# A change to a kernel

A Trainium2 kernel in raw Bass. Each change is traced through the code before it is run; then its result is given, and at the end why.

## The inputs

From the reference program:

~~~python
kernel_name = 'mk_vit_tower_cls_d4_tok_img1024_r4_e944b1'
~~~

The reference program's inputs, by name, type and shape:

~~~text
x: float32 [8, 256, 256, 1]
cls_tok: float32 [1, 1, 256]
L0_tok_Wa: float32 [1024, 1]
L0_tok_ba: float32 [1]
L0_tok_Wd1: float32 [3072, 3]
L0_tok_bd1: float32 [3]
L0_tok_Wd2: float32 [12288, 3]
L0_tok_bd2: float32 [3]
L0_tok_Wd3: float32 [49152, 3]
L0_tok_bd3: float32 [3]
L0_attn_Wk: float32 [64, 256]
L0_attn_Wv: float32 [64, 256]
L0_attn_Wq: float32 [64, 256]
L0_attn_Wg: float32 [1, 256]
L0_attn_bg: float32 [1]
L0_attn_Wo: float32 [256, 64]
L0_ffn_norm_scale: float32 [256]
L0_ffn_w_router: float32 [8, 256]
L0_ffn_w_up: float32 [8, 1024, 256]
L0_ffn_w_down: float32 [8, 256, 512]
L1_attn_Wq_down: float32 [256, 1024]
L1_attn_Wk_down: float32 [256, 1024]
L1_attn_Wv_down: float32 [256, 1024]
L1_attn_Wq_up_c: float32 [64, 8]
L1_attn_Wq_up_e: float32 [64, 8]
L1_attn_Wk_up_c: float32 [64, 8]
L1_attn_Wk_up_e: float32 [64, 8]
L1_attn_Wv_up: float32 [64, 16]
L1_attn_Wc: float32 [256, 256]
L1_ffn_w_router: float32 [16, 256]
L1_ffn_gate_up_proj: float32 [16, 256, 1024]
L1_ffn_down_proj: float32 [16, 512, 256]
L1_ffn_w_gate: float32 [512, 256]
L1_ffn_w_up: float32 [512, 256]
L1_ffn_w_down: float32 [256, 512]
L2_attn_Win_f: float32 [1024, 256]
L2_attn_convw_f: float32 [512, 4]
L2_attn_convb_f: float32 [512]
L2_attn_Wx_f: float32 [80, 512]
L2_attn_Wdt_f: float32 [512, 16]
L2_attn_bdt_f: float32 [512]
L2_attn_Alog_f: float32 [512, 32]
L2_attn_Dp_f: float32 [512]
L2_attn_Wout_f: float32 [256, 512]
L2_attn_ln_g_f: float32 [256]
L2_attn_ln_b_f: float32 [256]
L2_attn_Win_b: float32 [1024, 256]
L2_attn_convw_b: float32 [512, 4]
L2_attn_convb_b: float32 [512]
L2_attn_Wx_b: float32 [80, 512]
L2_attn_Wdt_b: float32 [512, 16]
L2_attn_bdt_b: float32 [512]
L2_attn_Alog_b: float32 [512, 32]
L2_attn_Dp_b: float32 [512]
L2_attn_Wout_b: float32 [256, 512]
L2_attn_ln_g_b: float32 [256]
L2_attn_ln_b_b: float32 [256]
L2_attn_Wfuse: float32 [256, 512]
L2_attn_bfuse: float32 [256]
L2_ffn_gate_w: float32 [8, 256]
L2_ffn_down_w: float32 [8, 64, 256]
L2_ffn_down_b: float32 [8, 64]
L2_ffn_up_w: float32 [8, 256, 64]
L2_ffn_up_b: float32 [8, 256]
L3_attn_W_Q: float32 [256, 256]
L3_attn_W_K: float32 [256, 256]
L3_attn_W_V: float32 [256, 256]
L3_attn_W_K_prime: float32 [256, 256]
L3_attn_W_O: float32 [256, 256]
L3_attn_alpha: float32 []
L3_ffn_router_w: float32 [32, 256]
L3_ffn_router_b: float32 [32]
L3_ffn_weights1: float32 [32, 256, 64]
L3_ffn_bias1: float32 [32, 64]
L3_ffn_weights2: float32 [32, 64, 256]
L3_ffn_bias2: float32 [32, 256]
~~~

## The kernel

This version passes the check below. Parts that the changes do not touch are left out, as marked.

~~~python
from contextlib import ExitStack
import numpy as np
import concourse.bass as bass
from concourse import mybir
F32 = mybir.dt.float32
BF16 = mybir.dt.bfloat16
U32 = mybir.dt.uint32
ALU = mybir.AluOpType
ACT = mybir.ActivationFunctionType
AX = mybir.AxisListType.X
P = 128
B = 8
# ... lines 13 to 19 left out
class Turn:
    def __init__(self, i, per, credit=0):
        self.i, self.per, self.credit = i, per, credit
    def __call__(self, n):
        return self.i * self.per + (n + self.credit)
def signal(nc, ctx, name):
    return ctx.enter_context(nc.semaphore(name))
class Link:
    def __init__(self, eng, sem):
        self.eng, self.sem, self.i, self.per, self.k, self.done = eng, sem, None, 0, 0, 0
    def __call__(self, ins):
        ins.then_inc(self.sem, 1)
        self.k += 1
        at = self.done + self.k
        self.eng.wait_ge(self.sem, at if self.i is None else self.i * self.per + at)
# ... lines 35 to 69 left out
def section_tokens(nc, k, img, wa, wd, tok_b):
    rows = [IMG >> l for l in range(4)]
    cols = [8 >> l for l in range(4)]
    BB = 2
    G = 32
    with ExitStack() as ctx:
        sb = lambda name, shape: ctx.enter_context(nc.sbuf_tensor("tok_" + name, shape, F32))
        pix = sb("pix", [P, BB, cols[0], rows[0]])
        lo = sb("lo", [P, BB, cols[1], rows[0]])
        hi = sb("hi", [P, BB, cols[1], rows[0]])
# ... lines 80 to 97 left out
        with nc.Block() as block:
            @block.sync
            def _(sp):
                sp.dma_start(pix[:], img).then_inc(img_in, 16)
                for g in range(4):
                    for l in (1, 2, 3):
                        sp.dma_start(w[l][G * g:G * g + G], wd[l]).then_inc(w_in, 16)
                    sp.dma_start(wca[G * g:G * g + G], wa).then_inc(w_in, 16)
                sp.dma_start(bias[:], tok_b.partition_broadcast(P)).then_inc(w_in, 16)
# ... lines 107 to 118 left out
            def _(act):
                act.wait_ge(logits, 1)
                nc.scalar.activation(ex[:], lg[:], ACT.Exp).then_inc(exped, 1)
            @block.vector
            def _(dve):
# ... lines 124 to 133 left out
                for l in (1, 2, 3):
                    R, N = cols[l], rows[l]
                    L, Hh = lo[:, :, 0:R, 0:2 * N], hi[:, :, 0:R, 0:2 * N]
# ... lines 137 to 149 left out
                dve.wait_ge(w_in, 16 * 17)
                for j, l in enumerate((3, 2, 1)):
                    n = 3 * cols[l] * rows[l]
                    for bb in range(BB):
                        for s in range(3):
                            at = j * 6 + bb * 3 + s
# ... lines 156 to 173 left out
                nc.vector.tensor_tensor(lg3, lg3, mx[:].unsqueeze(2).broadcast_to([P, 6, 3]), ALU.subtract).then_inc(logits, 1)
# ... lines 175 to 181 left out
                for bb in range(BB):
                    nc.vector.tensor_scalar_mul(low[3][:, bb], low[3][:, bb], ex[:, 18 + bb:19 + bb])
                    for j, l in enumerate((3, 2, 1)):
                        for s in range(3):
                            at = j * 6 + bb * 3 + s
                            last = nc.vector.tensor_scalar_mul(det[l][:, bb, s], det[l][:, bb, s], ex[:, at:at + 1])
                link(last)
                for l in (3, 2, 1):
                    R, N = cols[l], rows[l]
# ... lines 191 to 199 left out
                    for bb in range(BB):
                        L, Hh = lo[:, bb, 0:R, 0:2 * N], hi[:, bb, 0:R, 0:2 * N]
# ... lines 202 to 209 left out
def layer_norm(nc, k, block, after=None):
# ... lines 211 to 235 left out
    def scalar(act):
# ... lines 237 to 242 left out
        def root(i):
# ... lines 244 to 248 left out
            nc.scalar.activation(rstd[:], rstd[:], ACT.Exp, scale=-0.5).then_inc(k.ln_std, 1)
# ... lines 250 to 254 left out
    def vector(dve, use=None):
        def center(i):
            dve.wait_ge(k.ln_mean, i + 1)
            nc.vector.tensor_tensor(k.x[:, :, i, :], k.h[:, :, i, :], ps[:, 0, 0:T].unsqueeze(1).broadcast_to([P, C, T]), ALU.subtract).then_inc(k.ln_cent, 1)
        def normalize(i):
            dve.wait_ge(k.ln_std, i + 1)
            nc.vector.tensor_tensor(k.x[:, :, i, :], k.x[:, :, i, :], rstd[:].unsqueeze(1).broadcast_to([P, C, T]), ALU.mult).then_inc(k.ln_free, 1)
# ... lines 262 to 271 left out
def section_memory(nc, k, wqv, wk, wg, bg, wo):
# ... lines 273 to 276 left out
    with ExitStack() as ctx:
        sb = lambda name, shape: ctx.enter_context(nc.sbuf_tensor("mem_" + name, shape, F32))
# ... lines 279 to 295 left out
        with nc.Block() as block:
            @block.sync
            def _(sp):
                for dst, src in ((w_g[:], wg), (nbg[:], bg.partition_broadcast(P)), (w_qv[:], wqv), (w_k[:], wk), (w_o[:], wo)):
                    sp.dma_start(dst, src).then_inc(s["w_in"], 16)
# ... lines 301 to 310 left out
            def _(pe):
                def gate_row(i):
                    if i == 0:
                        pe.wait_ge(s["w_ready"], 1)
# ... lines 315 to 368 left out
                pe.wait_ge(s["w_in"], 16 * 5)
# ... lines 370 to 382 left out
            def _(act):
# ... lines 384 to 395 left out
                def decay(i):
                    act.wait_ge(s["cols"], i + 1)
                    nc.scalar.activation(dec[:, i % 2, :], dec[:, i % 2, :], ACT.Exp).then_inc(s["decays"], 1)
                def take_reads(i):
# ... lines 400 to 402 left out
                    nc.scalar.mul(reads[:], p_r[0:M, 0:T], SC).then_inc(s["reads_out"], 1)
                ln_scalar(act)
                act.wait_ge(s["w_ready"], 1)
                act.wait_ge(s["z_done"], 1)
                nc.scalar.activation(gate[:], p_z[0:B, 0:T], ACT.Exp, bias=nbg[0:B, :], scale=-1.0).then_inc(s["exp_gate"], 1)
# ... lines 408 to 419 left out
            def _(dve):
                link = Link(dve, k.dve_link)
                def columns(i):
                    dve.wait_ge(s["spread"], i + 1)
                    nc.vector.tensor_scalar(dec[:, i % 2, 0:T], p_c[:, 0:T], ccol[:, 0, i:i + 1], 0.0, ALU.subtract, ALU.min)
                    nc.vector.tensor_scalar(dec[:, i % 2, T:S3], p_c[:, P:T], ccol[:, 1, i:i + 1], 0.0, ALU.subtract, ALU.min).then_inc(s["cols"], 1)
# ... lines 426 to 438 left out
                dve.wait_ge(s["w_in"], 16 * 5)
                nc.vector.tensor_copy(w_gd[:, :, 0:B * B:B + 1], w_g[:].unsqueeze(2).broadcast_to([P, C, B]))
                nc.vector.tensor_scalar_mul(nbg[:], nbg[:], -1.0).then_inc(s["w_ready"], 1)
# ... lines 442 to 501 left out
def section_attention(nc, k, tag, causal, scale, con, w_q, w_k, w_v, w_o, fold=None, rope=None, w_k2=None, alpha=None):
# ... lines 503 to 506 left out
    with ExitStack() as ctx:
        sb = lambda name, shape, dt=F32: ctx.enter_context(nc.sbuf_tensor(tag + "_" + name, shape, dt))
# ... lines 509 to 524 left out
        maskb, eyeb = sb("maskb", [P, 2, 3 * P], BF16), sb("eyeb", [P, P], BF16)
# ... lines 526 to 553 left out
        with nc.Block() as block:
            @block.sync
            def _(sp):
                ld = lambda dst, src: sp.dma_start(dst, src).then_inc(s["w_in"], 16)
# ... lines 558 to 576 left out
            def _(pool):
                def last_token(i):
# ... lines 579 to 581 left out
                    nc.gpsimd.tensor_copy(xl[:, i % 2], k.x[:, :, i, T - 1:T].broadcast_to([P, C, HEADS])).then_inc(s["xl_in"], 1)
                def last_value(i):
# ... lines 584 to 586 left out
                    nc.gpsimd.tensor_tensor(vlb[:, i % 2, :, :, 0:DH], vr[:, i % 2].rearrange("p (g j d) -> p g j d", j=J4, d=DH),
                                            eye16.rearrange("p (g j) -> p g j", j=J4).unsqueeze(3).broadcast_to([HEADS, G, J4, DH]), ALU.mult).then_inc(s["vl_in"], 1)
# ... lines 589 to 613 left out
            def _(pe):
# ... lines 615 to 625 left out
                pe.wait_ge(s["w_in"], 16 * n_in)
# ... lines 627 to 661 left out
                def scores(u, a, jp):
# ... lines 663 to 677 left out
                    for t in range(2):
                        for o in range(2):
                            if row:
                                j = 2 * jp + o
                                r = slice(32 * j, 32 * j + 32)
                                at, w = (t * P, (t + 1) * P) if causal else (t * 256, 256)
                                ins1 = nc.tensor.matmul(dst1[:, o, at:at + w], q[r, b1, t * P:t * P + P], kk[r, b1, a, 0:w], start=not causal, stop=not causal or t == 1)
                        for o in range(2):
                            if col:
                                j = 2 * (1 - jp) + o
                                r = slice(32 * j, 32 * j + 32)
                                at, q0 = (t * 256, t * P) if causal else (t * 256, 0)
# ... lines 690 to 758 left out
                def last_out(i):
# ... lines 760 to 879 left out
            def _(dve):
# ... lines 881 to 887 left out
                for v in range(2):
                    nc.vector.tensor_copy(vlb[:, v, :, :, DH:32], eye16.rearrange("p (g j) -> p g j", j=J4).unsqueeze(3).broadcast_to([HEADS, G, J4, 32 - DH]))
                ins = nc.vector.tensor_copy(eyeb[:], k.ident[:])
                dve.wait_ge(s["w_in"], 16 * n_in)
# ... lines 892 to 922 left out
                def row_maxima(u, a, jp):
                    done(dve, "s1", u, a, jp)
                    src = bank("s1", u, a, jp)
                    js = slice(2 * jp, 2 * jp + 2)
                    if causal:
                        if u >= 2:
                            read_out(dve, "m", u - 2)
                        nc.vector.tensor_reduce(mp[:, u % 2, 0, js, MR], src[:, :, 0:P], AX, ALU.max)
                        ins = nc.vector.tensor_reduce(mp[:, u % 2, 1, js, MR], src[:, :, P:3 * P], AX, ALU.max)
                    else:
                        ins = nc.vector.tensor_reduce(mxr[:, a, js, :], src.rearrange("p o (t s) -> p o t s", t=2), AX, ALU.max)
# ... lines 934 to 983 left out
                def take_last_out(i):
                    done(dve, "lo", i)
                    released(nc.vector.tensor_tensor(lm[:, :, :, 0:DH], bank("lo", i)[0:HEADS, 0, 0:D].rearrange("p (g j d) -> p g j d", j=J4, d=DH),
                                                     eye16.rearrange("p (g j) -> p g j", j=J4).unsqueeze(3).broadcast_to([HEADS, G, J4, DH]), ALU.mult), "lo", i)
# ... lines 988 to 1019 left out
DI, NS_, RK, KC = 512, 32, 16, 4
DJ = DI // P
NQ_ = 8
QN = NS_ // NQ_
TU = T + KC - 1
def section_mamba(nc, k, con, dirs, bfuse):
    UN = 2 * B
    L = T - 1
    with ExitStack() as ctx:
        sb = lambda name, shape, dt=F32: ctx.enter_context(nc.sbuf_tensor("ssm_" + name, shape, dt))
        ps = lambda name, shape: ctx.enter_context(nc.psum_tensor("ssm_" + name, shape, F32))
        w_in, w_x = sb("win", [P, C, 2 * DI]), sb("wx", [P, DJ, 2 * NS_ + RK])
        w_dt = sb("wdt", [2 * NS_ + RK, DI])
        w_out, w_fu = sb("wout", [P, 2, DJ, D]), sb("wfu", [P, C, D])
        w_mid, skip = sb("wmid", [P, 2, DJ]), sb("skip", [P, 2, DJ, P])
        cols = sb("cols", [P, 2, DJ, KC + 3])
# ... lines 1036 to 1042 stand in the diff
        rank = sb("rank", [2 * NS_ + RK, T])
        cb = sb("cb", [P, NS_, L])
        eyeb = sb("eyeb", [3 * NS_, NS_], BF16)
        da = sb("da", [P, 2, NQ_, L])
        hs = sb("hs", [P, 2, NQ_, L])
        hc = sb("hc", [P, 2, NQ_, L])
        bc_l = sb("bcl", [P, 2, 2, NS_])
        h_l = sb("hl", [P, 2, DJ, NS_])
        da_l, t_l = sb("dal", [P, DJ, NS_]), sb("tl", [P, DJ, NS_])
        y_l = sb("yl", [P, 2, DJ])
        e1, e2 = sb("e1", [P, DJ, T]), sb("e2", [P, DJ, T])
# ... lines 1054 to 1068 stand in the diff
                body(2 * m + 1, 1, 0, 0, 0)
                body(2 * m + 2, 0, 0, 0, 0)
            body(B - 1, 1, 0, 0, 1)
            body(B, 0, 1, 0, 1)
            with eng.Fori(0, B // 2 - 1) as m:
                body(2 * m + (B + 1), 1, 1, 1, 1)
                body(2 * m + (B + 2), 0, 1, 1, 1)
            body(UN - 1, 1, 1, 1, None)
        def per_unit(eng, sem, u, per):
            n = [0]
            def link(ins):
                n[0] += 1
                assert n[0] <= per
                ins.then_inc(sem, 1)
                eng.wait_ge(sem, u * per + n[0])
            return link
        with nc.Block() as block:
            @block.sync
            def _(sp):
                f, b = dirs
# ... lines 1089 to 1096 stand in the diff
                for dst, src in ((w_in[:], b["win"]), (w_x[:], b["wx"]), (w_dt[2 * NS_:], b["wdt"])):
                    sp.dma_start(dst, src).then_inc(s["in_back"], 16)
                sp.wait_ge(s["f_done"], B)
                sp.dma_start(w_fu[:], b["wfu"]).then_inc(s["out_back"], 16)
            @block.gpsimd
            def _(pool):
                pool.wait_ge(k.ln_free, B + 1)
                pool.sem_inc(s["hc_done"], 4)
                def take(u, d):
                    dst = k.xb[:, :, 0:T] if d == 0 else k.xb[:, :, T - 1::-1]
                    nc.gpsimd.tensor_copy(dst, k.x[:, :, bass.ds(image(u, d), 1), :].rearrange("p c o t -> p c (o t)")).then_inc(s["x_in"], 1)
                def lead(v):
                    nc.gpsimd.memset(e2[:, :, 0:3], 0.0)
                    nc.gpsimd.memset(dt2[:, v, :, 0:2], 0.0)
                    nc.gpsimd.memset(dtu2[:, v, :, 0:1], 0.0).then_inc(s["lead"], 1)
                def taps(u, v, pair):
                    link = per_unit(pool, s["conv_link"], u * 2 + pair, KC - 1)
                    pool.wait_ge(s["proj_free"], Turn(u, 8, 2)(2 * pair + 2))
                    j = slice(2 * pair, 2 * pair + 2)
                    for src in (e2[:, j], dt2[:, v, j], dtu2[:, v, j]):
                        link(nc.gpsimd.tensor_tensor(e1[:, j], e1[:, j], src, ALU.add))
                def cut(u, m):
# ... lines 1119 to 1135 stand in the diff
                    link = per_unit(pool, s["last_link"], u, 4)
                    nc.gpsimd.tensor_tensor(y_l[:, 1, :], uc2[:, v, :, L], cols[:, d, :, KC + 2], ALU.mult)
                    over_j = lambda ap: ap.unsqueeze(1).broadcast_to([P, DJ, NS_])
                    link(nc.gpsimd.tensor_tensor(t_l[:], dtu2[:, v, :, L:T].broadcast_to([P, DJ, NS_]), over_j(bc_l[:, v, 0]), ALU.mult))
                    pool.wait_ge(s["decay_l"], u + 1)
                    settle(pool, k)
                    link(nc.gpsimd.tensor_tensor(h_l[:, v], h_l[:, v], da_l[:], ALU.mult))
                    link(nc.gpsimd.tensor_tensor(t_l[:], t_l[:], h_l[:, v], ALU.add))
                    nc.gpsimd.tensor_tensor(t_l[:], t_l[:], over_j(bc_l[:, v, 1]), ALU.mult).then_inc(s["sum_l"], 1)
                def last_gate(u, v):
                    pool.wait_ge(s["y_last"], u + 1)
                    settle(pool, k)
                    nc.gpsimd.tensor_tensor(y_l[:, 0, :], y_l[:, 0, :], y_l[:, 1, :], ALU.add).then_inc(s["last_link"], 1)
                    pool.wait_ge(s["last_link"], u * 4 + 4)
                    settle(pool, k)
                    nc.gpsimd.tensor_tensor(zs2[:, v, :, L], zs2[:, v, :, L], y_l[:, 0, :], ALU.mult).then_inc(s["z_last"], 1)
                def body(u, v, d, before, after):
                    scanned, summed, c_free = Turn(u, SUB, 4), Turn(u, NCH, 2), Turn(u, NS_, 2)
                    for n in range(NCH):
# ... lines 1155 to 1157 left out
                        for half in range(2):
                            part_ = slice(4 * half, 4 * half + 4)
# ... lines 1160 to 1162 left out
                            settle(pool, k)
                            if (n, half) == (4, 1) and before is not None:
                                last_gate(u - 1, 1 - v)
                            nc.gpsimd.tensor_copy(h_l[:, v, j, q * NQ_ + 4 * half:q * NQ_ + 4 * half + 4], hs[:, n % 2, part_, L - 1])
                            nc.gpsimd.tensor_tensor(hc[:, n % 2, part_], hs[:, n % 2, part_], cb[:, q * NQ_ + 4 * half:q * NQ_ + 4 * half + 4, :], ALU.mult).then_inc(s["hc_done"], 1)
                        if before is not None:
                            if n == 0:
                                last_rate(u - 1, 1 - v, before)
# ... lines 1171 to 1179 stand in the diff
                            if n == 2:
                                pool.wait_ge(s["dt_set"], Turn(u, DJ)(DJ))
                                settle(pool, k)
                                lead(1 - v)
                            if n in (5, 6):
                                taps(u + 1, 1 - v, n - 5)
# ... lines 1186 to 1202 stand in the diff
                last_gate(UN - 1, 1)
# ... lines 1204 to 1211 stand in the diff
                        ins = nc.tensor.matmul(pm[:, n % 2, 0:T], w_in[:, c, n * P:n * P + P], k.xb[:, c, 0:T], start=(c == 0), stop=(c == C - 1))
                    ins.then_inc(s["proj_done"], 1)
                def b_c_rank(u, v):
                    pe.wait_ge(s["proj_free"], Turn(u, 8, 2)(8))
                    pe.wait_ge(s["uc_done"], u + 1)
                    for j in range(DJ):
                        ins = nc.tensor.matmul(pm[0:2 * NS_ + RK, 0, 0:T], w_x[:, j, :], uc2[:, v, j, :], start=(j == 0), stop=(j == DJ - 1))
                    ins.then_inc(s["xd_done"], 1)
                def time_step(u, j):
                    if j == 0:
                        pe.wait_ge(s["xd_out"], u + 1)
                    r = slice(2 * NS_, 2 * NS_ + RK)
                    if j >= 2:
                        pe.wait_ge(s["dt_free"], Turn(u, DJ)(j if j == 3 else 1))
# ... lines 1226 to 1232 stand in the diff
                        ins = nc.tensor.matmul(pm[:, 0, m * NS_:m * NS_ + NS_], src[:, v, L:T].broadcast_to([3 * NS_, P]), eyeb[:], start=True, stop=True)
                    ins.then_inc(s["last_bc"], 1)
                def spread_b(u, v, p):
# ... lines 1236 to 1242 stand in the diff
                    if m % 2 == 0:
                        pe.wait_ge(s["hc_done"], Turn(u, 2 * NCH, 4)(2 * n + m // 2 + 1))
                    if m == 0 and q == 0:
                        pe.wait_ge(s["ys_done"], Turn(u, DJ, 2)(j - 1))
                    if m == 0 and q == 0:
                        nc.tensor.matmul(py[:, j % 2, 0:L], skip[:, d, j, :], uc2[:, v, j, 0:L], start=True, stop=False)
                    for o in range(2):
                        st = 2 * m + o
                        ins = nc.tensor.matmul(py[:, j % 2, 0:L], k.ident[:], hc[:, n % 2, st, :], start=False, stop=(q == QN - 1 and st == NQ_ - 1))
                    if m == 3:
                        ins.then_inc(s["y_free"], 1)
                def outward(u, v, d, m):
                    if m == 0:
                        pe.wait_ge(s["ys_done"], Turn(u, DJ, 2)(DJ))
                        pe.wait_ge(s["z_last"], u + 1)
                    c = m // 2
                    for j in (2 * (m % 2), 2 * (m % 2) + 1):
                        ins = nc.tensor.matmul(pm[:, c, 0:T], w_out[:, d, j, c * P:c * P + P], zs2[:, v, j, :], start=(j == 0), stop=(j == DJ - 1))
                    if m == 3:
                        ins.then_inc(s["o_done"], 1)
                def variance(u):
                    pe.wait_ge(s["sqd"], u + 1)
                    for c in range(C):
                        ins = nc.tensor.matmul(pm[:, 1, 0:T], k.mean[:], k.ln_sq[:, c, :], start=(c == 0), stop=(c == C - 1))
                    ins.then_inc(s["var"], 1)
                def fuse(u, c):
                    pe.wait_ge(s["normed"], u + 1)
                    for cc in range(C):
                        ins = nc.tensor.matmul(pm[:, c, 0:T], w_fu[:, cc, c * P:c * P + P], k.ln_cen[:, cc, :], start=(cc == 0), stop=(cc == C - 1))
                    if c == 0:
                        ins.then_inc(s["f_done"], 1)
                def body(u, v, d, before, after):
                    if before is not None:
                        pe.wait_ge(s["f_out"], u + 1)
                    pe.wait_ge(s["dt_free"], Turn(u, DJ)(DJ))
                    pe.wait_ge(s["last_out"], u + 1)
                    for n in range(NCH):
                        for m in range(4):
# ... lines 1281 to 1291 left out
                            if after is not None:
                                if (n, m) == (4, 0):
                                    if (after, d) == (1, 0):
                                        pe.wait_ge(s["in_back"], 16 * 3)
                                    pe.wait_ge(s["x_in"], u + 2)
                                    pe.wait_ge(s["c_free"], Turn(u, NS_, 2)(NS_))
# ... lines 1298 to 1311 left out
                                if (n, m) == (14, 2):
                                    if before is not None:
                                        pe.wait_ge(s["f_out"], u + 2)
                                    spread_last(u + 1, 1 - v)
                            if before is not None:
                                if n == 6:
                                    if m == 0:
                                        if after is not None:
                                            pe.wait_ge(s["proj_free"], Turn(u + 1, 8, 2)(DJ))
                                        else:
                                            pe.wait_ge(s["c_free"], Turn(u, NS_, 2)(NS_))
                                    outward(u - 1, 1 - v, before, m)
                                if (n, m) == (11, 1):
                                    if after is not None:
                                        pe.wait_ge(s["dt_free"], Turn(u + 1, DJ)(2))
                                    variance(u - 1)
                                if (n, m) == (12, 2):
                                    fuse(u - 1, 1)
                                if (n, m) == (13, 0):
                                    if after is not None:
                                        pe.wait_ge(s["dt_free"], Turn(u + 1, DJ)(DJ))
                                    fuse(u - 1, 0)
                    if (before, d) == (0, 1):
                        pe.wait_ge(s["out_back"], 16)
# ... lines 1336 to 1344 stand in the diff
                pe.wait_ge(s["w_ready"], 2)
                units(pe, body)
                last = UN - 1
                for n in (NCH - 2, NCH - 1):
                    for m in range(4):
                        total(last, 1, 1, n, m)
                pe.wait_ge(s["f_out"], last + 2)
                for m in range(4):
                    outward(last, 1, 1, m)
                variance(last)
                fuse(last, 1)
                fuse(last, 0)
            @block.scalar
# ... lines 1358 to 1367 stand in the diff
                    if n == 0:
                        act.wait_ge(s["lead"], u + 1)
                    act.wait_ge(s["proj_done"], Turn(u, 8)(n + 1))
                    for m, dst in enumerate((e2[:, n, 3:T], dt2[:, v, n, 2:T], dtu2[:, v, n, 1:T])):
                        nc.scalar.activation(dst, pm[:, n % 2, 0:T - (KC - 1 - m)], ACT.Copy, scale=cols[:, d, n, m:m + 1])
                    nc.scalar.activation(e1[:, n, :], pm[:, n % 2, 0:T], ACT.Identity, bias=cols[:, d, n, KC:KC + 1], scale=cols[:, d, n, KC - 1:KC]).then_inc(s["proj_free"], 1)
                def take_z(u, v):
                    for n in range(DJ):
                        act.wait_ge(s["proj_done"], Turn(u, 8)(DJ + n + 1))
                        nc.scalar.activation(zs2[:, v, n, :], pm[:, n % 2, 0:T], ACT.Silu).then_inc(s["proj_free"], 1)
                    act.wait_ge(s["conv_link"], Turn(u, 2 * (KC - 1))(2 * (KC - 1)))
                    nc.scalar.activation(uc2[:, v], e1[:], ACT.Silu).then_inc(s["uc_done"], 1)
                    act.preload_act_table_set("natural_log_exp_and_others")
                def take_rank(u):
                    act.wait_ge(s["xd_done"], u + 1)
                    nc.scalar.copy(rank[:], pm[0:2 * NS_ + RK, 0, 0:T]).then_inc(s["xd_out"], 1)
                    act.wait_ge(s["xd_out"], u + 1)
                    nc.scalar.copy(part[:, 0, :], rank[0:2 * NS_, :]).then_inc(s["part_set"], 1)
                def second(u):
                    act.wait_ge(s["part_cut"], 2 * u + 1)
                    nc.scalar.copy(part[:, 1, :], rank[0:2 * NS_, :]).then_inc(s["part_set"], 1)
                def stack(u, v):
                    act.wait_ge(s["part_cut"], 2 * u + 2)
                    for m, src in enumerate((part[:, 0], part[:, 1], rank)):
                        at = slice(m * NS_, m * NS_ + NS_)
                        nc.scalar.copy(bst2[at, v, :], src[0:NS_, :])
                        ins = nc.scalar.copy(cst2[at, v, :], src[NS_:2 * NS_, :])
                    ins.then_inc(s["stacked"], 1)
                def take_dt(u, v, d, j):
                    act.wait_ge(s["dt_done"], Turn(u, DJ)(j + 1))
                    src = pm[:, int(j == 1), 0:T]
                    nc.scalar.activation(dt2[:, v, j, :], src, ACT.Relu, bias=cols[:, d, j, KC + 1:KC + 2])
                    nc.scalar.activation(e1[:, j, :], src, ACT.Abs, bias=cols[:, d, j, KC + 1:KC + 2]).then_inc(s["dt_free"], 1)
                def soften(u, v):
                    hlink = per_unit(act, s["act_head"], u, 2)
                    act.wait_ge(s["dt_free"], Turn(u, DJ)(DJ))
                    hlink(nc.scalar.activation(e1[:], e1[:], ACT.Exp, scale=-1.0))
# ... lines 1405 to 1410 stand in the diff
                def square(u):
                    act.wait_ge(s["o_out"], u + 1)
                    nc.scalar.activation(k.ln_sq[:], k.ln_cen[:], ACT.Square).then_inc(s["sqd"], 1)
                def root(u):
                    act.wait_ge(s["var"], u + 1)
                    per_unit(act, s["act_tail"], u, 1)(nc.scalar.activation(k.ln_rstd[:], pm[:, 1, 0:T], ACT.Ln, bias=k.eps[:, 0:1]))
                    nc.scalar.activation(pm[:, 1, 0:T], k.ln_rstd[:], ACT.Exp, scale=-0.5).then_inc(s["std"], 1)
                def affine(u, d):
                    act.wait_ge(s["scaled"], u + 1)
                    for c in range(C):
                        ins = nc.scalar.activation(k.ln_cen[:, c, :], k.ln_cen[:, c, :], ACT.Identity, bias=lnc[:, d, 1, c:c + 1], scale=lnc[:, d, 0, c:c + 1])
                    ins.then_inc(s["normed"], 1)
                def decay(u, v, d, n, m, free):
                    j, q = n // QN, n % QN
                    if q == 0 and m == 0:
                        act.wait_ge(s["dt_set"], Turn(u, DJ)(j + 1))
                    if free is not None:
                        act.wait_ge(s["b_free"], free)
                    for o in range(2):
                        st = q * NQ_ + 2 * m + o
                        ins = nc.scalar.activation(da[:, n % 2, 2 * m + o, 1:L], dt2[:, v, j, 1:L], ACT.Exp, scale=a_n[:, d, j, st:st + 1])
                    ins.then_inc(s["da_done"], 1)
                def take_last(u, v):
                    act.wait_ge(s["last_bc"], u + 1)
                    nc.scalar.copy(bc_l[:, v], pm[:, 0, 0:2 * NS_].rearrange("p (m n) -> p m n", m=2)).then_inc(s["last_out"], 1)
                def decay_last(u):
                    act.wait_ge(s["rate_l"], u + 1)
                    nc.scalar.activation(da_l[:], da_l[:], ACT.Exp).then_inc(s["decay_l"], 1)
                def body(u, v, d, before, after):
                    for n in range(NCH):
# ... lines 1441 to 1450 left out
                        for m in range(4):
                            free = Turn(u, SUB, 4)(4 * (n - 1) + m + 1) if n or before is not None else None
# ... lines 1453 to 1456 left out
                            if n < QN:
                                for o in range(2):
                                    st = NQ_ * n + 2 * m + o
                                    act.wait_ge(s["c_done"], Turn(u, NS_)(st + 1))
                                    nc.scalar.copy(cb[:, st, :], pm[:, st % 2, 0:L]).then_inc(s["c_free"], 1)
                        if n == 1 and before is not None:
                            decay_last(u - 1)
                        if after is not None:
# ... lines 1465 to 1474 left out
                                take_dt(u + 1, 1 - v, after, 0)
                                take_dt(u + 1, 1 - v, after, 1)
                                second(u + 1)
                            if n == 11:
                                take_dt(u + 1, 1 - v, after, 2)
                            if n == 12:
                                take_dt(u + 1, 1 - v, after, 3)
                                soften(u + 1, 1 - v)
# ... lines 1483 to 1499 stand in the diff
                last = UN - 1
                decay_last(last)
                take_out(last)
                square(last)
                root(last)
                affine(last, 1)
            @block.vector
            def _(dve):
                ln_vector(dve)
# ... lines 1509 to 1518 stand in the diff
                for dd in range(2):
                    for j in range(DJ):
                        ins = nc.vector.tensor_scalar(skip[:, dd, j, :], k.ident[:], cols[:, dd, j, KC + 2:KC + 3], None, ALU.mult)
                ins.then_inc(s["w_ready"], 1)
                dve.sem_inc(s["b_free"], 4)
                dve.sem_inc(s["y_free"], 2)
                dve.sem_inc(s["ys_done"], 2)
                dve.sem_inc(s["f_out"], 2)
                def out_chunk(u, v, d, j):
                    dve.wait_ge(s["y_free"], Turn(u, NCH, 2)((j + 1) * QN))
                    nc.vector.tensor_tensor(zs2[:, v, j, 0:L], zs2[:, v, j, 0:L], py[:, j % 2, 0:L], ALU.mult).then_inc(s["ys_done"], 1)
                def out_last(u):
                    dve.wait_ge(s["sum_l"], u + 1)
                    nc.vector.tensor_reduce(y_l[:, 0, :], t_l[:], AX, ALU.add).then_inc(s["y_last"], 1)
                def scale(u):
                    dve.wait_ge(s["std"], u + 1)
                    nc.vector.tensor_tensor(k.ln_cen[:], k.ln_cen[:], pm[:, 1, 0:T].unsqueeze(1).broadcast_to([P, C, T]), ALU.mult).then_inc(s["scaled"], 1)
                def add(u, d):
                    dve.wait_ge(s["f_done"], u + 1)
                    for c in range(C):
                        hb = k.h[:, c, bass.ds(image(u, d), 1), :].rearrange("p o t -> p (o t)")
                        if d == 0:
                            ins = nc.vector.scalar_tensor_tensor(out=hb, in0=pm[:, c, 0:T], scalar=lnc[:, 0, 2, c:c + 1], in1=hb, op0=ALU.add, op1=ALU.add)
                        else:
                            ins = nc.vector.tensor_tensor(hb, hb, pm[:, c, T - 1::-1], ALU.add)
                    ins.then_inc(s["f_out"], 1)
                def product(u, v, p):
                    j = p // (4 * QN)
                    if p % (4 * QN) == 0:
                        dve.wait_ge(s["dt_set"], Turn(u, DJ)(j + 1))
                    b2 = pb[:, p % 4]
                    dve.wait_ge(s["b_done"], Turn(u, SUB)(p + 1))
                    nc.vector.tensor_tensor(b2, b2, dtu2[:, v, j:j + 1, 0:L].broadcast_to([P, 2, L]), ALU.mult).then_inc(s["b_set"], 1)
                def body(u, v, d, before, after):
                    for n in range(NCH):
                        q = n % QN
                        j = n // QN
                        for m in range(4):
# ... lines 1557 to 1561 left out
                            if m % 2 == 0:
                                dve.wait_ge(s["hc_done"], Turn(u, 2 * NCH, 4)(2 * n + m // 2 - 3))
                            dve.wait_ge(s["da_done"], Turn(u, SUB)(p + 1))
                            dve.wait_ge(s["b_set"], Turn(u, SUB)(p + 1))
                            two = lambda ap: ap.rearrange("p s t -> p (s t)")
                            nc.vector.tensor_tensor_scan(two(hs[:, n % 2, 2 * m:2 * m + 2, :]), two(da[:, n % 2, 2 * m:2 * m + 2, :]), two(pb[:, p % 4]), 0.0, ALU.mult, ALU.add).then_inc(s["b_free"], 1)
# ... lines 1568 to 1586 left out
def section_adapters(nc, k, w_g, w_d, b_d, w_u, b_u):
    E, BN = 8, 64
    HC = E * BN // P
    with ExitStack() as ctx:
        sb = lambda name, shape, dt=F32: ctx.enter_context(nc.sbuf_tensor("ada_" + name, shape, dt))
# ... lines 1592 to 1597 left out
        st = sb("st", [B, 4])
# ... lines 1599 to 1606 left out
        py = k.ln_ps
        s = {n: signal(nc, ctx, "ada_" + n) for n in "w_in pooled logits sm_in sm_out diag_set spread gates_set h_done h_act h_scaled y_done y_out".split()}
        ln_tensor, ln_scalar, ln_vector = layer_norm(nc, k, None)
        with nc.Block() as block:
            @block.sync
            def _(sp):
                for dst, src in ((wg[:], w_g), (wd[:], w_d), (wu[:], w_u), (bd[:], b_d), (bu[:], b_u), (iota[:], k.iota[0:E].partition_broadcast(P))):
                    sp.dma_start(dst, src).then_inc(s["w_in"], 16)
            @block.tensor
            def _(pe):
# ... lines 1617 to 1633 left out
                pe.wait_ge(s["w_in"], 16 * 6)
# ... lines 1635 to 1648 left out
            def _(act):
                ln_scalar(act)
                act.wait_ge(s["sm_in"], 1)
                nc.scalar.activation(ex[:], lg[:], ACT.Exp).then_inc(s["sm_out"], 1)
                act.wait_ge(s["w_in"], 16 * 6)
# ... lines 1654 to 1663 left out
            def _(dve):
# ... lines 1665 to 1669 left out
                def scale(i):
                    dve.wait_ge(s["h_act"], 2 * i + 2)
                    g = gcol[:, i, :].unsqueeze(2).broadcast_to([P, HC, T])
# ... lines 1673 to 1682 left out
                link(nc.vector.tensor_reduce(st[:, 0:1], pl[0:B, 0:E], AX, ALU.max))
                nc.vector.tensor_scalar(lg[:], pl[0:B, 0:E], st[:, 0:1], None, ALU.subtract).then_inc(s["sm_in"], 1)
                dve.wait_ge(s["w_in"], 16 * 6)
                dve.wait_ge(s["sm_out"], 1)
                link(nc.vector.tensor_reduce(st[:, 1:2], ex[:], AX, ALU.add))
                link(nc.vector.reciprocal(st[:, 1:2], st[:, 1:2]))
                link(nc.vector.tensor_scalar(ex[:], ex[:], st[:, 1:2], None, ALU.mult))
                link(nc.vector.max(mx[:], ex[:]))
                link(nc.vector.max_index(ix[:], mx[:], ex[:]))
                link(nc.vector.tensor_tensor(st[:, 2:3], mx[:, 0:1], mx[:, 1:2], ALU.add))
# ... lines 1693 to 1700 left out
                nc.vector.tensor_tensor(diag[:], wt[:].unsqueeze(1).broadcast_to([B, B, E]), k.ident[0:B, 0:B].unsqueeze(2).broadcast_to([B, B, E]), ALU.mult).then_inc(s["diag_set"], 1)
# ... lines 1702 to 1718 left out
NCK = -(-NTOK // P)
# ... lines 1720 to 1722 left out
NCK = -(-NTOK // P)
def chunk_width(m):
    return min(P, NTOK - m * P)
def section_sparse(nc, k, tag, E, top, w_router, w_up, w_down, b_router=None, scale=None, shared=False):
# ... lines 1727 to 1735 left out
    with ExitStack() as ctx:
        sb = lambda name, shape, dt=F32: ctx.enter_context(nc.sbuf_tensor(tag + "_" + name, shape, dt))
# ... lines 1738 to 1748 left out
        mx, st, gt = sb("mx", [P, 2, NCK]), sb("st", [P, NCK]), sb("gt", [P, 3, NCK])
# ... lines 1750 to 1799 left out
        with nc.Block() as block:
            @block.sync
            def _(sp):
# ... lines 1803 to 1813 left out
                sp.dma_start(x_dram.rearrange("(r p) d -> p r d", p=P), zero[:].unsqueeze(1).broadcast_to([P, NBLK, D])).then_inc(s["zeroed"], 16)
# ... lines 1815 to 1862 left out
            def _(pe):
# ... lines 1864 to 1869 left out
                def variance(i):
                    pe.wait_ge(s["sqd"], i + 1)
# ... lines 1872 to 1875 left out
                    ins.then_inc(s["var"], 1)
                def turn_and_route(i):
                    if i == 0:
                        pe.wait_ge(s["rw_set"], 1)
                    for m in chunks_of[i]:
                        w = chunk_width(m)
                        at = slice(m * P, m * P + w)
# ... lines 1883 to 2002 left out
            def _(act):
                act.preload_act_table_set("natural_log_exp_and_others")
                def square(i):
                    act.wait_ge(s["cent"], i + 1)
                    if i >= 2:
                        act.wait_ge(s["var"], i - 1)
                    nc.scalar.activation(sq[i % 2][:], k.x[:, :, i, :], ACT.Square).then_inc(s["sqd"], 1)
                def root(i):
                    act.wait_ge(s["var"], i + 1)
# ... lines 2012 to 2017 left out
                    nc.scalar.activation(rstd[:, i % 2], rstd[:, i % 2], ACT.Exp, scale=-0.5).then_inc(s["std"], 1)
# ... lines 2019 to 2032 left out
                if glu:
                    act.wait_ge(s["gate_in"], 1)
                    nc.scalar.activation(gt[:, 2, :], gt[:, 2, :], ACT.Exp).then_inc(s["exp_in"], 1)
# ... lines 2036 to 2055 left out
                def activate(b):
# ... lines 2057 to 2061 left out
                    else:
# ... lines 2063 to 2065 left out
                        nc.scalar.activation(ht[0:64, b % 2, :], pu[0:64, b % 2, 0, 0:P], ACT.Relu, bias=wt[0:64, b % WR, 128 + D:129 + D]).then_inc(s["hid_in"], 1)
                def take_result(b):
# ... lines 2068 to 2070 left out
                    nc.scalar.activation(yo[:, b % YR, :], pl[:, 1, 0:D], ACT.Copy if glu else ACT.Relu).then_inc(s["y_in"], 1)
# ... lines 2072 to 2083 left out
            def _(dve):
# ... lines 2085 to 2105 left out
                def center(i):
                    dve.wait_ge(s["mean"], i + 1)
                    nc.vector.tensor_tensor(k.x[:, :, i, :], k.h[:, :, i, :], pu[:, i % 2, 0, 0:T].unsqueeze(1).broadcast_to([P, C, T]), ALU.subtract).then_inc(s["cent"], 1)
                def normalize(i):
                    dve.wait_ge(s["std"], i + 1)
# ... lines 2111 to 2142 left out
                if K == 2:
                    nc.vector.tensor_tensor(gt[:, 2, :], mx[:, 1, :], mx[:, 0, :], ALU.subtract).then_inc(s["gate_in"], 1)
# ... lines 2145 to 2241 left out
        sb = lambda name, shape, dt=F32: ctx.enter_context(nc.sbuf_tensor(name, shape, dt))
# ... lines 2243 to 2323 left out
def layouts(i):
# ... lines 2325 to 2374 left out
    a["sel"] = np.tile(np.eye(NS_, dtype=np.float32), (3, 1))
# ... lines 2376 to 2402 left out
~~~

## The check

Each version is built for the chip and then run in the instruction-level simulator with its race detector on. The run must end, and the outputs must be finite and agree with the reference within bounds. A version can fail by a data race, a semaphore race, a deadlock, NaN or inf, wrong values, a read of memory that it has not written, or a refusal by the build. The simulator fills memory that was never written with NaN and refuses most reads of bytes that still belong to an earlier tile.

## Change 1, to the kernel above

~~~diff
--- before.py
+++ after.py
@@ -1036,7 +1036,6 @@
         a_n = sb("an", [P, 2, DJ, NS_])
         lnc = sb("lnc", [P, 2, 3, C])
         eye3 = sb("eye3", [3 * NS_, NS_])
-        sel = sb("sel", [3 * NS_, NS_, P], BF16)
         uc2, zs2, dt2, dtu2 = (sb(n, [P, 2, DJ, T]) for n in ("uc", "zs", "dt", "dtu"))
         part = sb("part", [2 * NS_, 2, T], BF16)
         bst2, cst2 = sb("bst", [3 * NS_, 2, T], BF16), sb("cst", [3 * NS_, 2, T], BF16)
@@ -1054,15 +1053,17 @@
         pb = ps("pb", [P, 4, 2, L])
         py = ps("py", [P, 2, BANK])
         pm = k.ln_ps
-        names = ("w_in w_ready sel_set rates in_back out_back x_in proj_done proj_free lead uc_done xd_done xd_out part_set part_cut stacked last_bc last_out rate_l decay_l sum_l y_last z_last dt_done "
+        names = ("w_first w_in w_ready eye_set rates in_back out_back x_in proj_done proj_free lead uc_done xd_done xd_out part_set part_cut stacked last_bc last_out rate_l decay_l sum_l y_last z_last dt_done "
                  "dt_free dt_exp dt_set c_done c_free b_done b_free da_done b_set hc_done y_free ys_done o_done o_out "
-                 "sqd var std scaled normed f_done f_out conv_link soft_link last_link act_head act_tail").split()
+                 "sqd var std scaled normed f_done f_out conv_link soft_link soft_low soft_top last_link act_head act_tail").split()
         s = {n: signal(nc, ctx, "ssm_" + n) for n in names}
         ln_tensor, ln_scalar, ln_vector = layer_norm(nc, k, None)
         NCH = DJ * QN
         SUB = 4 * NCH
         def image(u, d):
             return u - B * d
+        def one_state(n):
+            return eyeb[:, n:n + 1].broadcast_to([3 * NS_, P])
         def units(eng, body):
             body(0, 0, 0, None, 0)
             with eng.Fori(0, B // 2 - 1) as m:
@@ -1089,8 +1090,8 @@
                 first = ((w_in[:], f["win"]), (cols[:, 0], f["cols"]), (w_x[:], f["wx"]), (w_dt[2 * NS_:], f["wdt"]), (a_n[:, 0], f["alog"]),
                          (a_n[:, 1], b["alog"]), (cols[:, 1], b["cols"]), (w_out[:, 0], f["wout"]), (w_out[:, 1], b["wout"]), (w_fu[:], f["wfu"]), (lnc[:, 0, 0:2], f["ln"]),
                          (lnc[:, 1, 0:2], b["ln"]), (lnc[:, 0, 2], bfuse), (eye3[:], con["sel"]))
-                for dst, src in first:
-                    sp.dma_start(dst, src).then_inc(s["w_in"], 16)
+                for n, (dst, src) in enumerate(first):
+                    sp.dma_start(dst, src).then_inc(s["w_first" if n < 2 else "w_in"], 16)
                 sp.wait_ge(s["proj_done"], 8 * B)
                 sp.wait_ge(s["xd_done"], B)
                 sp.wait_ge(s["dt_done"], DJ * B)
@@ -1119,17 +1120,28 @@
                     pool.wait_ge(s["part_set"], 2 * u + m + 1)
                     r = slice(0, 2 * NS_)
                     nc.gpsimd.tensor_tensor(rank[r, :], rank[r, :], part[:, m, :], ALU.subtract).then_inc(s["part_cut"], 1)
-                def soften(u, v, j):
-                    link = per_unit(pool, s["soft_link"], u * DJ + j, 5)
-                    if j == 0:
+                def cut_low(u, v, lo, hi, at):
+                    w, js = hi - lo, slice(lo, hi)
+                    link = soft_link(u, at)
+                    if lo == 0:
                         pool.wait_ge(s["dt_exp"], u + 1)
-                    link(nc.gpsimd.tensor_tensor(e1[:, j, :], e1[:, j, :], dtu2[:, v, j, :], ALU.mult))
-                    link(nc.gpsimd.tensor_tensor(e1[:, j, :], e1[:, j, :], e2[:, j, :], ALU.subtract))
+                    link(nc.gpsimd.tensor_tensor(e1[:, js], e1[:, js], dtu2[:, v, js], ALU.mult), w)
+                    nc.gpsimd.tensor_tensor(e1[:, js], e1[:, js], e2[:, js], ALU.subtract).then_inc(s["soft_low"], w)
+                def soften(u, v, lo, hi, at):
+                    w, js = hi - lo, slice(lo, hi)
+                    link = soft_link(u, at)
+                    pool.wait_ge(s["soft_top"], Turn(u, DJ)(hi))
                     settle(pool, k)
-                    link(nc.gpsimd.tensor_scalar_max(e1[:, j, :], e1[:, j, :], 0.0))
-                    link(nc.gpsimd.tensor_tensor(e1[:, j, :], e1[:, j, :], e2[:, j, :], ALU.add))
-                    link(nc.gpsimd.tensor_tensor(dt2[:, v, j, :], dt2[:, v, j, :], e1[:, j, :], ALU.add))
-                    nc.gpsimd.tensor_tensor(dtu2[:, v, j, :], dt2[:, v, j, :], uc2[:, v, j, :], ALU.mult).then_inc(s["dt_set"], 1)
+                    link(nc.gpsimd.tensor_tensor(e1[:, js], e1[:, js], e2[:, js], ALU.add), w)
+                    link(nc.gpsimd.tensor_tensor(dt2[:, v, js], dt2[:, v, js], e1[:, js], ALU.add), w)
+                    nc.gpsimd.tensor_tensor(dtu2[:, v, js], dt2[:, v, js], uc2[:, v, js], ALU.mult).then_inc(s["dt_set"], w)
+                def soft_link(u, at):
+                    n = [at]
+                    def link(ins, w):
+                        n[0] += w
+                        ins.then_inc(s["soft_link"], w)
+                        pool.wait_ge(s["soft_link"], u * 3 * DJ + n[0])
+                    return link
                 def last_rate(u, v, d):
                     nc.gpsimd.tensor_tensor(da_l[:], a_n[:, d], dt2[:, v, :, L:T].broadcast_to([P, DJ, NS_]), ALU.mult).then_inc(s["rate_l"], 1)
                 def last_token(u, v, d):
@@ -1171,9 +1183,7 @@
                             if n == 2:
                                 last_token(u - 1, 1 - v, before)
                         if n == 0:
-                            soften(u, v, 2)
-                        if n == 2:
-                            soften(u, v, 3)
+                            soften(u, v, 2, 4, 8)
                         if after is not None:
                             if n == 1:
                                 take(u + 1, after)
@@ -1186,17 +1196,19 @@
                             if n in (9, 10):
                                 cut(u + 1, n - 9)
                             if n == 12:
-                                soften(u + 1, 1 - v, 0)
-                            if n == 14:
-                                soften(u + 1, 1 - v, 1)
+                                cut_low(u + 1, 1 - v, 0, 4, 0)
+                            if n == 13:
+                                soften(u + 1, 1 - v, 0, 2, 4)
                 take(0, 0)
                 lead(0)
                 for pair in range(2):
                     taps(0, 0, pair)
                 for m in range(2):
                     cut(0, m)
-                for j in range(2):
-                    soften(0, 0, j)
+                cut_low(0, 0, 0, 1, 0)
+                soften(0, 0, 0, 1, 1)
+                cut_low(0, 0, 1, 4, 3)
+                soften(0, 0, 1, 2, 6)
                 units(pool, body)
                 last_rate(UN - 1, 1, 1)
                 last_token(UN - 1, 1, 1)
@@ -1204,8 +1216,7 @@
             @block.tensor
             def _(pe):
                 ln_tensor(pe)
-                pe.wait_ge(s["sel_set"], 1)
-                pe.wait_ge(s["w_in"], 16 * 14)
+                pe.wait_ge(s["w_first"], 16 * 2)
                 def project(u, n):
                     pe.wait_ge(s["proj_free"], Turn(u, 8, 2)(n - 1))
                     for c in range(C):
@@ -1226,7 +1237,7 @@
                     nc.tensor.matmul(pm[:, int(j == 1), 0:T], w_dt[r, j * P:j * P + P], rank[r, :], start=True, stop=True).then_inc(s["dt_done"], 1)
                 def spread_c(u, v, n):
                     pe.wait_ge(s["c_free"], Turn(u, NS_, 2)(n - 1))
-                    nc.tensor.matmul(pm[:, n % 2, 0:L], sel[:, n, :], cst2[:, v, 0:L], start=True, stop=True).then_inc(s["c_done"], 1)
+                    nc.tensor.matmul(pm[:, n % 2, 0:L], one_state(n), cst2[:, v, 0:L], start=True, stop=True).then_inc(s["c_done"], 1)
                 def spread_last(u, v):
                     pe.wait_ge(s["stacked"], u + 1)
                     for m, src in enumerate((bst2, cst2)):
@@ -1236,7 +1247,7 @@
                     pe.wait_ge(s["b_free"], Turn(u, SUB, 4)(p - 3))
                     for o in range(2):
                         st = 2 * (p % (NS_ // 2)) + o
-                        ins = nc.tensor.matmul(pb[:, p % 4, o, :], sel[:, st, :], bst2[:, v, 0:L], start=True, stop=True)
+                        ins = nc.tensor.matmul(pb[:, p % 4, o, :], one_state(st), bst2[:, v, 0:L], start=True, stop=True)
                     ins.then_inc(s["b_done"], 1)
                 def total(u, v, d, n, m):
                     j, q = n // QN, n % QN
@@ -1336,9 +1347,11 @@
                 pe.wait_ge(s["x_in"], 1)
                 for n in range(8):
                     project(0, n)
+                pe.wait_ge(s["w_in"], 16 * 12)
                 b_c_rank(0, 0)
                 for j in range(DJ):
                     time_step(0, j)
+                pe.wait_ge(s["eye_set"], 1)
                 spread_last(0, 0)
                 for p in range(2):
                     spread_b(0, 0, p)
@@ -1358,10 +1371,7 @@
             def _(act):
                 ln_scalar(act)
                 link = Link(act, k.act_link)
-                act.wait_ge(s["w_in"], 16 * 14)
-                act.wait_ge(s["rates"], 1)
-                link(nc.scalar.activation(a_n[:], a_n[:], ACT.Exp))
-                link(nc.scalar.mul(a_n[:], a_n[:], -1.0))
+                act.wait_ge(s["w_first"], 16 * 2)
                 act.sem_inc(s["proj_free"], 2)
                 act.sem_inc(s["c_free"], 2)
                 def take_u(u, v, d, n):
@@ -1405,6 +1415,9 @@
                     nc.scalar.activation(dtu2[:, v], e1[:], ACT.Identity, bias=k.ones[:, 0:1], scale=-0.5)
                     hlink(nc.scalar.activation(e2[:], e1[:], ACT.Ln, bias=k.ones[:, 0:1]))
                     act.sem_inc(s["dt_exp"], 1)
+                def soft_top(u, lo, hi):
+                    act.wait_ge(s["soft_low"], Turn(u, DJ)(hi))
+                    nc.scalar.activation(e1[:, lo:hi], e1[:, lo:hi], ACT.Relu).then_inc(s["soft_top"], hi - lo)
                 def take_out(u):
                     act.wait_ge(s["o_done"], u + 1)
                     nc.scalar.copy(k.ln_cen[:], pm[:, :, 0:T]).then_inc(s["o_out"], 1)
@@ -1483,17 +1496,25 @@
                             if n == 13:
                                 stack(u + 1, 1 - v)
                             if n == 14:
+                                soft_top(u + 1, 0, 4)
                                 take_last(u + 1, 1 - v)
                 for n in range(DJ):
                     take_u(0, 0, 0, n)
                 take_z(0, 0)
+                act.wait_ge(s["rates"], 1)
+                link(nc.scalar.activation(a_n[:], a_n[:], ACT.Exp))
+                nc.scalar.mul(a_n[:], a_n[:], -1.0).then_inc(s["rates"], 1)
                 take_rank(0)
+                act.wait_ge(s["w_in"], 16 * 12)
                 for j in range(DJ):
                     take_dt(0, 0, 0, j)
                 second(0)
                 soften(0, 0)
+                soft_top(0, 0, 1)
                 stack(0, 0)
+                soft_top(0, 1, 4)
                 take_last(0, 0)
+                act.wait_ge(s["rates"], 2)
                 for m in range(4):
                     decay(0, 0, 0, 0, m, None)
                 units(act, body)
@@ -1509,10 +1530,10 @@
                 dve.wait_ge(k.ln_free, B + 1)
                 link = Link(dve, k.dve_link)
                 link(nc.vector.memset(da[:, :, :, 0:1], 0.0))
-                dve.wait_ge(s["w_in"], 16 * 14)
+                dve.wait_ge(s["w_first"], 16 * 2)
+                dve.wait_ge(s["w_in"], 16 * 12)
                 nc.vector.tensor_scalar_min(a_n[:], a_n[:], 83.0).then_inc(s["rates"], 1)
-                nc.vector.tensor_copy(eyeb[:], eye3[:])
-                nc.vector.tensor_copy(sel[:], eye3[:].unsqueeze(2).broadcast_to([3 * NS_, NS_, P])).then_inc(s["sel_set"], 1)
+                nc.vector.tensor_copy(eyeb[:], eye3[:]).then_inc(s["eye_set"], 1)
                 link(nc.vector.tensor_reduce(w_mid[:], w_out[:], AX, ALU.add))
                 link(nc.vector.tensor_scalar_mul(w_mid[:], w_mid[:], 1.0 / D))
                 nc.vector.tensor_tensor(w_out[:], w_out[:], w_mid[:].unsqueeze(3).broadcast_to([P, 2, DJ, D]), ALU.subtract).then_inc(s["w_ready"], 1)
~~~

### Trace

1. Hunks, in order.
 - `sel` is dropped from SBUF.
 - Semaphores: `sel_set` goes; `w_first`, `eye_set`, `soft_low`, `soft_top` arrive. `one_state(n)` is a stride-0 view of `eyeb`.
 - SP: the first two loads signal `w_first`, the rest `w_in`.
 - Pool: `soften` splits into `cut_low` and `soften` over ranges of j, with weighted increments and new call sites at n = 0, 12, 13 and in the prologue.
 - PE: start waits on `w_first`, later on `w_in` and `eye_set`; spreads use `one_state`.
 - ACT: the `a_n` work moves behind `take_z`; `soft_top` does the Relu on `e1`.
 - DVE: waits on both load semaphores, signals `eye_set`.

2. Load counts. `first` has 14 entries; `n < 2` gives two to `w_first` (`w_in[:]`, `cols[:, 0]`), leaving 12, so `16 * 2` and `16 * 12` are full totals and no partial DMA count is waited on. On PE, `project` reads `w_in` and `k.xb`: covered by `w_first` and `x_in`. `b_c_rank` reads `w_x` and `time_step` reads `w_dt`: both after `w_in` 192. On ACT, `take_u(0, 0, 0, n)` reads only `cols[:, 0]`. `take_dt` and everything later follows `pe`-independent `act.wait_ge(s["w_in"], 16 * 12)`. DVE waits for both before touching `a_n`, `eye3`, `cols` and `w_out`. SP's reload of `w_in`, `w_x` and `w_dt` sits behind `proj_done`, `xd_done` and `dt_done`, which PE raises after those waits.

3. Does an earlier `proj_free` credit let PE write `pm` (= `k.ln_ps`) while the layer norm still reads it? PE has `pe.wait_ge(s["x_in"], 1)` before `project(0, n)`, and Pool raises `x_in` only after `pool.wait_ge(k.ln_free, B + 1)`, the last normalize on DVE, which itself waits for ACT's `ln_std`. The wait on `x_in` covers it.

4. New stationary operand. `eyeb[:, n:n + 1].broadcast_to([3 * NS_, P])` is bf16, 96 partitions, 128 columns of step 0. Value for column p is `eye3[k, n]`, exactly what `sel[k, n, p]` held. `spread_last` already feeds a stride-0 stationary operand of the same shape, and step 0 is inside the column-step range the Trainium skill (TensorE page) gives for fast weight load. The moving operand is unchanged. `eyeb` is written by DVE with `.then_inc(s["eye_set"], 1)`; PE waits for it before `spread_last(0, 0)` and the first `spread_b`. DVE never rewrites it. Legal and written in time.

5. `a_n`. DVE clamps and raises `rates` to 1. ACT waits for 1, links Exp, then multiplies by -1 raising `rates` to 2, and waits for 2 before the first `decay`. Can `rates >= 1` be met by the other increment? ACT's own increment is later in ACT's stream than that wait, so only DVE's meets it. Pool's `last_rate` first reads `a_n` in unit 1, after `hs` chunks that depend on ACT decays issued past the `rates` 2 wait. Exp is in the set preloaded at the end of `take_z`. `Link` now counts one instruction and waits for one; its increment and wait agree. How the shared semaphore is reset is left out.

6. `soft_link` totals, 12 per unit. Unit 0: `cut_low(0,1)` at 0 goes to 1; `soften(0,1)` at 1 goes to 3; `cut_low(1,4)` at 3 goes to 6; `soften(1,2)` at 6 goes to 8; in the body, `soften(2,4)` at 8 goes to 12. Unit 1 on: base 12u, `cut_low(0,4)` to 4, `soften(0,2)` at 4 to 8, `soften(2,4)` at 8 to 12. Matches `u * 3 * DJ`. Largest value is 192.

7. The other weighted counts: `soft_low` is 1+3, then 4; `soft_top` the same; `dt_set` 1+1+2, then 2+2. All make DJ = 4 per unit. `soften(1,2)` waits `soft_top` 2 and sees the jump from 1 to 4, whose Relu covers j 1..3. Waits for `dt_set` 3 (j = 2) are met by the jump to 4, later than needed but sound. Each of these semaphores is raised only by compute instructions of one engine, so no alternative increment can satisfy a wait. Weighted increments: the Trainium skill's main page says compute semaphores increment by 1, and `then_inc(..., w)` uses 2, 3 and 4 on Pool and ACT. Is that a refusal? The same page's rule is bare, and no printed check refuses it; the passing code's larger steps on compute engines are `sem_inc` only. This stays a residual risk.

8. Prologue cycle check. Pool: `cut(0,1)`, `cut_low(0,1)` (waits `dt_exp` 1), `soften(0,1)` (waits `soft_top` 1), `cut_low(1,4)`, `soften(1,2)` (waits `soft_top` 2). ACT: `soften`, `soft_top(0,1)` (waits `soft_low` 1), `stack` (waits `part_cut` 2, already past), `soft_top(1,4)` (waits `soft_low` 4, reached without anything further from ACT), `take_last` (waits PE, which needs `stacked` and `eye_set`), then decay. No cycle.

9. Steady state. Pool at n = 13 stops in `soften(u+1)` until ACT's n = 14. ACT at n = 14 first issues decays for the next chunk, 15, whose `free` names scans of chunk 13 (4*(n-1)+m+1 at n = 14). DVE's scans of 13 wait `hc_done` 2*13+m//2-3 = 23 or 24, that is Pool's chunk 11. Pool has issued chunk 13's products before stopping. The order inside ACT puts `soft_top` before `take_last`, so PE's (14,2) `spread_last` and `f_out` are not in the chain. PE's `total` trails by two chunks (the epilogue handles NCH-2 and NCH-1), needing at most chunk 12. `soft_top` waits on `soft_low`, from Pool n = 12, which needs `dt_exp` from ACT n = 12. The chain is acyclic on printed lines; parts of the ACT, DVE and PE bodies are left out.

10. Next unit's chunk 0 needs `dt_set` 1, given at Pool n = 13, before ACT and DVE reach the boundary. Chunk j = 2 needs `soften(2,4)`, issued at n = 0 of the unit.

11. Data lifetimes. Between Pool n = 12 and the next unit's n = 0, `e1[:, 2:4]` and `e2[:, 2:4]` must survive. Their next writers are `lead` (after `dt_set` 4u+4) and `take_u`, which waits `lead`. ACT's Relu overwrites `e1` only after the subtraction's own `soft_low` increment, and Pool reads it only after `soft_top`. `dtu2` as factor is read by `cut_low`, linked, before `soften` overwrites it. The subtract in `cut_low` follows the multiply through a link wait, which the Q7 cores need.

12. Values: relu(e1*dtu2 - e2) + e2 equals the old max form. Relu is in every table set. `sel` frees 8 KiB per partition.

13. Nothing traced leads to a failure. The riskiest access is ACT's in-place Relu over `e1` between two Pool stages, closed by `act.wait_ge(s["soft_low"], Turn(u, DJ)(hi))` and `pool.wait_ge(s["soft_top"], Turn(u, DJ)(hi))`. The remaining doubts are the multi-unit increments and the unseen body lines. A pass is expected.

Verdict before the run: it passes the check (chance of passing: 85 in 100).

### Result

The version passed the check. It also gave the right result on a Trainium2 chip.

## Why change 1 passed

A near version deadlocked:

~~~text
DeadlockException: Deadlock detected!
simulate(): machine quiescent with 8 timeline(s) still parked — deadlock:
  Core 0: PL waits for an instruction of its own.
  The program has branches, so an instruction said to be still to come may never run.
  Core 0: PL is stuck at I-11704 (TensorTensor, kernel.py:1136): ssm_soft_link (Sem164) is 2 and must be >= 5. PL I-11704 (TensorTensor, kernel.py:1136) would add 1, but PL is stuck at it; 40 more instructions would add to it.
[cut]
~~~

From that version to this one:

~~~diff
--- before.py
+++ after.py
@@ -1121,14 +1121,14 @@
                     r = slice(0, 2 * NS_)
                     nc.gpsimd.tensor_tensor(rank[r, :], rank[r, :], part[:, m, :], ALU.subtract).then_inc(s["part_cut"], 1)
-                def cut_low(u, v, lo, hi):
+                def cut_low(u, v, lo, hi, at):
                     w, js = hi - lo, slice(lo, hi)
-                    link = soft_link(u, lo)
+                    link = soft_link(u, at)
                     if lo == 0:
                         pool.wait_ge(s["dt_exp"], u + 1)
                     link(nc.gpsimd.tensor_tensor(e1[:, js], e1[:, js], dtu2[:, v, js], ALU.mult), w)
                     nc.gpsimd.tensor_tensor(e1[:, js], e1[:, js], e2[:, js], ALU.subtract).then_inc(s["soft_low"], w)
-                def soften(u, v, lo, hi):
+                def soften(u, v, lo, hi, at):
                     w, js = hi - lo, slice(lo, hi)
-                    link = soft_link(u, DJ + 2 * lo)
+                    link = soft_link(u, at)
                     pool.wait_ge(s["soft_top"], Turn(u, DJ)(hi))
                     settle(pool, k)
@@ -1184,5 +1184,5 @@
                                 last_token(u - 1, 1 - v, before)
                         if n == 0:
-                            soften(u, v, 2, 4)
+                            soften(u, v, 2, 4, 8)
                         if after is not None:
                             if n == 1:
@@ -1197,7 +1197,7 @@
                                 cut(u + 1, n - 9)
                             if n == 12:
-                                cut_low(u + 1, 1 - v, 0, 4)
+                                cut_low(u + 1, 1 - v, 0, 4, 0)
                             if n == 13:
-                                soften(u + 1, 1 - v, 0, 2)
+                                soften(u + 1, 1 - v, 0, 2, 4)
                 take(0, 0)
                 lead(0)
@@ -1206,8 +1206,8 @@
                 for m in range(2):
                     cut(0, m)
-                cut_low(0, 0, 0, 1)
-                soften(0, 0, 0, 1)
-                cut_low(0, 0, 1, 4)
-                soften(0, 0, 1, 2)
+                cut_low(0, 0, 0, 1, 0)
+                soften(0, 0, 0, 1, 1)
+                cut_low(0, 0, 1, 4, 3)
+                soften(0, 0, 1, 2, 6)
                 units(pool, body)
                 last_rate(UN - 1, 1, 1)
~~~

The easiest place to break is the running base of `soft_link`. `link` waits for `u * 3 * DJ + n[0]`, and `n[0]` starts at `at`, so `at` must equal what Pool has already added in that unit.

In the prologue the order is interleaved, and the calls pass 0, 1, 3 and 6: `cut_low` leaves 1, `soften(0, 0, 0, 1, 1)` leaves 3, `cut_low(0, 0, 1, 4, 3)` leaves 6, and `soften(0, 0, 1, 2, 6)` leaves 8. The body's `soften(u, v, 2, 4, 8)` ends at 12.

The near version used `soft_link(u, DJ + 2 * lo)`, which assumes that all four low cuts came first. After `cut_low(0, 0, 0, 1)` the count is 1. The first linked add of `soften` makes it 2, while the wait asks for 4 + 1 = 5. This matches the message: `ssm_soft_link` is 2, must be >= 5, and Pool is stuck at a TensorTensor of its own that would add 1.

In the steady state the old formula gives 4 and 8, the same as the new arguments. Only the prologue broke. The rule that a wait on one's own count must not exceed what was issued before it comes from the code and the message.

The trace in hindsight. The forecast was right. Step 6 decided it: its bases 0, 1, 3, 6, 8 and the end at 12 recount correctly, and 16 units give 192. Step 11 says of the link between multiply and subtract "which the Q7 cores need". Both instructions cover the same 128 partitions from the same start, so each core reads only what it wrote; the Trainium skill's GPSIMD page asks for a wait when a different core wrote the bytes.

The result settles step 7's doubt: increments of 2, 3 and 4 on Pool and of 3 and 4 on ACT (its `soft_top` calls have widths 1, 3 and 4, never 2) build and run, on the chip too, although the Trainium skill's main page says compute semaphores increment by 1. Step 5 left the reset of the link semaphore open, and step 9 rested partly on left-out body lines; the pass shows no fault there.

To carry over. When linked work is split into ranges and its prologue issues them in another order than the loop, add up the semaphore's count call by call in each order and compare it with the base that each call's wait assumes.
